# A change to a kernel

A Trainium2 kernel in Tile for eight cores. Each change is traced through the code before it is run; then its result is given, and at the end why.

## The inputs

From the reference program:

~~~python
kernel_name = 'mk_seq_postln_d1_jaxref_r8_ef3ef9'
_drawn_inputs = setup_float32
def setup_float32(seed: int=0):
    np.random.seed(seed)
    _w = jnp.asarray
    def _L0_attn_setup():
        import jax, jax.numpy as jnp
        import numpy as np
        HIDDEN = 512
        NHQ = 32
        NHKV = 8
        HEAD_DIM = HIDDEN // NHQ
        THETA = 10000.0
        def _rope(x, theta_base):
            b, h, s, d = x.shape
            inv_freq = 1.0 / theta_base ** (jnp.arange(0, d, 2, dtype=jnp.float32)[:d // 2] / d)
            freqs = jnp.arange(s, dtype=jnp.float32)[:, None] * inv_freq[None, :]
            cos = jnp.cos(freqs).astype(x.dtype)
            sin = jnp.sin(freqs).astype(x.dtype)
            x1, x2 = (x[..., :d // 2], x[..., d // 2:])
            return jnp.concatenate([x1 * cos - x2 * sin, x2 * cos + x1 * sin], axis=-1)
        key = jax.random.key(0)
        ks = jax.random.split(key, 5)
        std = 1.0 / np.sqrt(HIDDEN)
        x = jax.random.normal(ks[0], (2, 256, HIDDEN), dtype=jnp.float32)
        Wq = jax.random.normal(ks[1], (HIDDEN, HIDDEN), dtype=jnp.float32) * std
        Wk = jax.random.normal(ks[2], (HIDDEN, NHKV * HEAD_DIM), dtype=jnp.float32) * std
        Wv = jax.random.normal(ks[3], (HIDDEN, NHKV * HEAD_DIM), dtype=jnp.float32) * std
        Wo = jax.random.normal(ks[4], (HIDDEN, HIDDEN), dtype=jnp.float32) * std
        return {'x': x, 'Wq': Wq, 'Wk': Wk, 'Wv': Wv, 'Wo': Wo}
    _L0_attn_in = _L0_attn_setup()
    def _L0_ffn_setup():
        import jax, jax.numpy as jnp
        import numpy as np
        TOP_K = 2
        key = jax.random.key(0)
        k0, k1, k2 = jax.random.split(key, 3)
        B, S, D, H, E = (4, 256, 512, 512, 8)
        sc = 1.0 / np.sqrt(D).astype(np.float32)
        x = jax.random.normal(k0, (B, S, D), dtype=jnp.float32)
        W_gate = jax.random.normal(k1, (D, E), dtype=jnp.float32) * sc
        b_gate = jnp.zeros((E,), dtype=jnp.float32)
        W_e = jax.random.normal(k2, (E, D, H), dtype=jnp.float32) * sc
        b_e = jnp.zeros((E, H), dtype=jnp.float32)
        return {'x': x, 'W_gate': W_gate, 'b_gate': b_gate, 'W_e': W_e, 'b_e': b_e}
    _L0_ffn_in = _L0_ffn_setup()
    _d = {'L0_attn_x': _L0_attn_in['x'], 'L0_attn_Wq': _L0_attn_in['Wq'], 'L0_attn_Wk': _L0_attn_in['Wk'], 'L0_attn_Wv': _L0_attn_in['Wv'], 'L0_attn_Wo': _L0_attn_in['Wo'], 'L0_ffn_W_gate': _L0_ffn_in['W_gate'], 'L0_ffn_b_gate': _L0_ffn_in['b_gate'], 'L0_ffn_W_e': _L0_ffn_in['W_e'], 'L0_ffn_b_e': _L0_ffn_in['b_e']}
    _x0 = _d['L0_attn_x']
    _d['L0_attn_x'] = jax.random.normal(jax.random.fold_in(jax.random.key(0), 1), (2, 1024, 512), dtype=_x0.dtype)
    del _x0
    return _d
def setup_float32(seed=0):
    import zlib
    import numpy as np
    out = dict(_drawn_inputs(seed))
    spreads = {'L0_ffn_b_gate': (0.0, 0.1), 'L0_ffn_b_e': (0.0, 0.1)}
    factors = {}
    for name, (base, spread) in spreads.items():
        noise = np.random.default_rng([zlib.crc32(name.encode()), seed]).standard_normal(out[name].shape)
        drawn = base * np.exp(spread * noise) if base else spread * noise
        out[name] = jnp.asarray(drawn.astype(out[name].dtype))
    for name, factor in factors.items():
        out[name] = (out[name] * factor).astype(out[name].dtype)
    return out
def setup_inputs():
    return {k: jnp.asarray(v).astype(jnp.bfloat16) for k, v in setup_float32(0).items()}
~~~

## The kernel

This version passes the check below.

~~~python
from contextlib import ExitStack
import ml_dtypes
import numpy as np
import concourse.bass as bass
from concourse import mybir
from concourse.libnrt import PhysicalAddress, get_dma_mask_from_physical, logical_to_physical_core_id
BF = mybir.dt.bfloat16
F32 = mybir.dt.float32
F16 = mybir.dt.float16
ALU = mybir.AluOpType
ACTF = mybir.ActivationFunctionType
ENG = mybir.EngineType
AX = mybir.AxisListType
S, D, NH, NKV, HD, E = 1024, 512, 32, 8, 16, 8
P = 128
def input_shard_spec():
    return {"L0_attn_x": ("core_a", None, None)}
def _tables():
    inv = 1.0 / 10000.0 ** (np.arange(0, HD, 2, dtype=np.float32) / HD)
    fr = np.arange(S, dtype=np.float32)[:, None] * inv[None, :]
    cos, sin = np.cos(fr), np.sin(fr)
    cosf = np.concatenate([cos, cos], 1)
    sinf = np.concatenate([-sin, sin], 1)
    g = 32 * np.arange(4)[:, None, None] + np.arange(32)[None, None, :]
    tok = 4 * (128 * np.arange(2)[:, None, None, None] + g[None]) + np.arange(4)[None, None, :, None]
    kt = np.zeros((P, 2, 4, 4, 32), np.float32)
    for j in range(4):
        kt[32 * j:32 * j + 16] = np.moveaxis(cosf[tok], -1, 0)
        kt[32 * j + 16:32 * j + 32] = np.moveaxis(sinf[tok], -1, 0)
    qt = np.zeros((4, P, 2, 32), np.float32)
    for i in range(4):
        t = 4 * (128 * np.arange(2)[None, :] + np.arange(128)[:, None]) + i
        qt[i, :, :, :16] = cosf[t]
        qt[i, :, :, 16:] = sinf[t]
    m, j, r, g = np.ogrid[:64, :2, :4, :32]
    tm = np.stack([np.where(4 * (32 * j + g) + r <= 4 * m + i, 0.0, -1e30).reshape(64, 256) for i in range(4)])
    mk = np.zeros((4, P, 32), np.float32)
    for i in range(4):
        for r in range(4):
            for g in range(32):
                mk[i, 32 * r + g] = (4 * g + r <= 4 * np.arange(32) + i)
    return kt.reshape(P, 1024), qt.reshape(4, P, 64), mk, tm
def kernel(tc, ins, outs):
    nc = tc.nc
    x, out = ins["L0_attn_x"], outs[0]
    Wq, Wk, Wv, Wo = (ins["L0_attn_" + n] for n in ("Wq", "Wk", "Wv", "Wo"))
    Wg, bg, We, be = (ins["L0_ffn_" + n] for n in ("W_gate", "b_gate", "W_e", "b_e"))
    kt_np, qt_np, mk_np, tm_np = _tables()
    bfnp = ml_dtypes.bfloat16
    ktab_d = nc.inline_tensor(kt_np.astype(np.float16), name="ktab")
    qtab_d = nc.inline_tensor(qt_np.astype(np.float32), name="qtab")
    mask_d = nc.inline_tensor(mk_np.astype(bfnp), name="cmask")
    tmask_d = nc.inline_tensor(tm_np.astype(bfnp), name="tmaskd")
    id_np = np.concatenate([np.eye(P), np.tile(np.eye(64), (2, 1))], 1).astype(np.float32)
    id_d = nc.inline_tensor(id_np.astype(bfnp), name="ident")
    nbe_d = nc.dram_tensor("nbe_dram", [E, D], BF)
    pid = nc.partition_id()
    ii = pid & 3
    with ExitStack() as st:
        cst = st.enter_context(tc.sbuf_pool(name="cst", bufs=1))
        wk2 = st.enter_context(tc.sbuf_pool(name="wk2", bufs=2))
        ppool = st.enter_context(tc.sbuf_pool(name="pp", bufs=6))
        rpool = st.enter_context(tc.sbuf_pool(name="rp", bufs=6))
        psS = st.enter_context(tc.psum_pool(name="psS", bufs=2))
        psO = st.enter_context(tc.psum_pool(name="psO", bufs=1))
        psM = st.enter_context(tc.psum_pool(name="psM", bufs=3))
        idf = cst.tile([P, P + 64], BF, name="ident_sb")
        ident = idf[:, 0:P]
        fold = idf[:, P:P + 64]
        x_sb = [cst.tile([P, 4, D], BF, name=f"x_sb{t}") for t in range(2)]
        Wk_sb = cst.tile([P, 4, 128], BF, name="Wk_sb")
        Wv_sb = cst.tile([P, 4, 128], BF, name="Wv_sb")
        Wq_sb = cst.tile([P, 4, D], BF, name="Wq_sb")
        ktab = cst.tile([P, 2, 512], F16, name="ktab_sb")
        qtab = cst.tile([P, 2, 32], F32, name="qtab_sb")
        mask = cst.tile([P, 32], BF, name="mask_sb")
        xod = cst.tile([64, 4, D], BF, name="xod")
        ones = cst.tile([P, P], BF, name="ones")
        Wo_sb = cst.tile([P, 4, D], BF, name="Wo_sb")
        Wg_sb = cst.tile([P, 4, E], BF, name="Wg_sb")
        We_sb = cst.tile([P, E, 4, D], BF, name="We_sb")
        bgb = cst.tile([P, E], BF, name="bgb")
        bE = cst.tile([E, D], BF, name="bE")
        nbE = cst.tile([E, D], BF, name="nbE")
        nb2 = cst.tile([P, 4, D], BF, name="nb2")
        warm = cst.tile([P, 512], BF, name="warm")
        scr = cst.tile([P, 1], F32, name="scr")
        mhalf = cst.tile([P, 1], F32, name="mhalf")
        half = cst.tile([P, 1], F32, name="half")
        epsc = cst.tile([P, 1], F32, name="epsc")
        nc.vector.memset(warm[:], 0.0)
        nc.vector.memset(mhalf[:], -0.5)
        xv = x.rearrange("o (t p r) d -> (o t) p (r d)", t=2, p=P, r=4)
        nc.sync.dma_start(out=x_sb[0][:].rearrange("p r d -> p (r d)"), in_=xv[0])
        nc.scalar.dma_start(out=idf[:], in_=id_d[:, :])
        nc.scalar.dma_start(out=Wk_sb[:], in_=Wk.rearrange("(p k) n -> p k n", p=P))
        nc.sync.dma_start(out=Wq_sb[:], in_=Wq.rearrange("(p k) n -> p k n", p=P))
        nc.scalar.dma_start(out=ktab[:].rearrange("p t n -> p (t n)"), in_=ktab_d[:, :])
        nc.scalar.dma_start(out=Wv_sb[:], in_=Wv.rearrange("(p k) n -> p k n", p=P))
        nc.sync.dma_start(out=qtab[:].rearrange("p t n -> p (t n)"), in_=qtab_d[bass.ds(ii, 1), :, :].rearrange("o p n -> (o p) n"))
        nc.sync.dma_start(out=mask[:], in_=mask_d[bass.ds(ii, 1), :, :].rearrange("o p n -> (o p) n"))
        nc.sync.dma_start(out=Wo_sb[:], in_=Wo.rearrange("(p k) n -> p k n", p=P))
        nc.sync.dma_start(out=x_sb[1][:].rearrange("p r d -> p (r d)"), in_=xv[1])
        xov = x.rearrange("o (s p r) d -> p (o s) r d", s=4, p=64, r=4)
        xon = xov[:, :, bass.ds(ii, 1), :].rearrange("p s r d -> p s (r d)")
        nc.sync.dma_start(out=xod[0:64], in_=xon)
        nc.sync.dma_start(out=Wg_sb[:], in_=Wg.rearrange("(p k) n -> p k n", p=P))
        nc.sync.dma_start(out=bE[:], in_=be[:, :])
        nc.sync.dma_start(out=bgb[:], in_=bg.rearrange("(o e) -> o e", o=1).to_broadcast([P, E]))
        for e in range(E):
            nc.sync.dma_start(out=We_sb[:, e], in_=We[e].rearrange("(p k) n -> p k n", p=P))
        def warmup(n, wps=None):
            if wps is None:
                wps = psM.tile([P, 512], F32, name="wps", tag="m")[:]
            for i in range(n):
                nc.tensor.matmul(wps, lhsT=warm[:, 0:P], rhs=warm[:, 0:wps.free_size()], start=True, stop=True)
        Vaug = cst.tile([P, 8, 8, 32], BF, name="Vaug")
        WkE = cst.tile([P, 4, 8, 2, HD], BF, name="WkE")
        xT = [cst.tile([P, 4, 4, P], BF, name=f"xT{t}") for t in range(2)]
        KT = [cst.tile([P, 2, 4, P], BF, name=f"KT{t}") for t in range(2)]
        QT = [cst.tile([P, 2, 4, P], BF, name=f"QT{t}") for t in range(2)]
        WoC = cst.tile([P, 4, D], BF, name="WoC")
        mxd = cst.tile([P, 4, 64], BF, name="mxd")
        O_tok = [cst.tile([64, D], BF, name=f"O_tok{s}") for s in range(4)]
        wmean = cst.tile([P, 4], F32, name="wmean")
        pinv = cst.tile([P, 1], BF, name="pinv")
        ninv = cst.tile([P, 1], BF, name="ninv")
        xhl = cst.tile([P, 4], F32, name="xhl")
        wtree = cst.tile([P, 4, 512], F32, name="wtree")
        land = [cst.tile([64, 8, 2 if i == 0 else 1, D], BF, name=f"land{i}") for i in range(3)]
        groups = [list(range(8))]
        mine = cst.tile([1, 1], F32, name="mine")
        every = cst.tile([1, 8, 1], F32, name="every")
        good = cst.tile([1, 1], mybir.dt.int32, name="good")
        rcpA = cst.tile([64, 8, 16], F32, name="rcpA")
        nmask = cst.tile([P, 32], F32, name="nmask")
        tmask = cst.tile([64, 256], BF, name="tmask")
        shared = [l[:] for l in land]
        st_cc = st.enter_context(ExitStack())
        cc = st_cc.enter_context(tc.collective(replica_groups=groups, shared_outs=shared + [every[:]], sems=4))
        def x_tr(t, r, act):
            o = xT[t][:].rearrange("p k b (r g) -> p r k b g", r=4)
            ps = psM.tile([P, 4, P], BF, name="xps", tag="m")
            for k in range(4):
                nc.tensor.transpose(ps[:, k, :], x_sb[t][:, r, k::4], ident)
            eng = nc.scalar.copy if act else nc.vector.tensor_copy
            eng(out=o[:, r], in_=ps[:].rearrange("p k (b g) -> p k b g", b=4))
        qps, qab, qds = {}, {}, {}
        xqs_ = {}
        def xq_copy(t):
            xq = xqs_[t] = wk2.tile([P, 4, P], BF, name="xq")
            xqs = xT[t][:].rearrange("p k b (r g) -> p (k b) r g", r=4)[:, :, bass.ds(ii, 1), :]
            nc.vector.tensor_copy(out=xq[:].rearrange("p k (b g) -> p (k b) g", b=4), in_=xqs.rearrange("p c r g -> p c (r g)"))
        def q_proj(t):
            xq = xqs_[t]
            qps[t] = psM.tile([P, D], F32, name="qp", tag="m")
            for k in range(4):
                nc.tensor.matmul(qps[t][:], lhsT=xq[:, k], rhs=Wq_sb[:, k], start=k == 0, stop=k == 3)
        def q_rope(t, f):
            qa = wk2.tile([P, 16, HD], F32, name="qa")
            qb = wk2.tile([P, 16, HD], F32, name="qb")
            qd = qds[t, f] = wk2.tile([P, 4, 4, 2, HD], BF, name="qd")
            qpv = qps[t][:].rearrange("p (f h d) -> p f h d", f=2, h=16)[:, f]
            cosb = qtab[:, t, 0:16].unsqueeze(1).to_broadcast([P, 16, HD])
            s0 = qtab[:, t, 16:24].unsqueeze(1).to_broadcast([P, 16, 8])
            s1 = qtab[:, t, 24:32].unsqueeze(1).to_broadcast([P, 16, 8])
            nc.vector.tensor_tensor(out=qa[:], in0=qpv, in1=cosb, op=ALU.mult)
            nc.vector.tensor_tensor(out=qb[:, :, 0:8], in0=qpv[:, :, 8:16], in1=s0, op=ALU.mult)
            nc.vector.tensor_tensor(out=qb[:, :, 8:16], in0=qpv[:, :, 0:8], in1=s1, op=ALU.mult)
            nc.vector.tensor_tensor(out=qd[:, :, :, 0, :].rearrange("p q j d -> p j q d"),
                                    in0=qa[:].rearrange("p (j q) d -> p j q d", j=4),
                                    in1=qb[:].rearrange("p (j q) d -> p j q d", j=4), op=ALU.add)
            qdf = qd[:].rearrange("p q j c d -> p (q j) c d")
            nc.vector.tensor_copy(out=qdf[:, :, 1, :], in_=qdf[:, :, 0, :])
        def q_tr(t, f, act):
            qtp = psM.tile([P, 4, P], BF, name="qtp", tag="m")
            qdv = qds[t, f][:].rearrange("p q j c d -> p q (j c d)")
            for q in range(4):
                nc.tensor.transpose(qtp[:, q], qdv[:, q], ident)
            (nc.scalar.copy if act else nc.vector.tensor_copy)(out=QT[t][:, f], in_=qtp[:])
        def k_proj(t, hf):
            kp = psM.tile([P, 512], F32, name="kp", tag="m")
            for k in range(4):
                nc.tensor.matmul(kp[:], lhsT=WkE[:, k, 4 * hf:4 * hf + 4].rearrange("p g c d -> p (g c d)"),
                                 rhs=xT[t][:, k].rearrange("p r q -> p (r q)"), start=k == 0, stop=k == 3)
            nc.vector.tensor_tensor(out=KT[t][:, hf].rearrange("p r q -> p (r q)"), in0=kp[:], in1=ktab[:, t], op=ALU.mult)
        def v_proj(t, act=False):
            vp = psM.tile([P, 4, 128], F32, name="vp", tag="m")
            for jb in range(4):
                for k in range(4):
                    nc.tensor.matmul(vp[:, jb], lhsT=xT[t][:, k, jb], rhs=Wv_sb[:, k], start=k == 0, stop=k == 3)
            (nc.scalar.copy if act else nc.vector.tensor_copy)(out=Vaug[:, 4 * t:4 * t + 4, :, 0:16].rearrange("p j g d -> p (j g) d"),
                                  in_=vp[:].rearrange("p j (g d) -> p (j g) d", g=8))
        def wo_mean():
            src = Wo_sb[:]
            for i in range(9):
                n = 256 >> i
                nxt = wtree[:, :, 512 - 2 * n:512 - n]
                nc.gpsimd.tensor_tensor(out=nxt, in0=src[:, :, 0:n], in1=src[:, :, n:2 * n], op=ALU.add)
                src = nxt
            nc.gpsimd.tensor_scalar(out=wmean[:], in0=src.rearrange("p k o -> p (k o)"), scalar1=1.0 / D, scalar2=None, op0=ALU.mult)
        def wo_center(k):
            nc.gpsimd.tensor_tensor(out=WoC[:, k:k + 2], in0=Wo_sb[:, k:k + 2], in1=wmean[:, k:k + 2].unsqueeze(2).to_broadcast([P, 2, D]), op=ALU.subtract)
        def x_mean():
            mp = psM.tile([P, 4], F32, name="mp", tag="m")
            for s in range(4):
                for h in range(2):
                    for k in range(4):
                        nc.tensor.matmul(mp[64 * h:64 * h + 64, s:s + 1], lhsT=xqs_[s // 2][:, k, 64 * (s % 2):64 * (s % 2) + 64], rhs=ninv[:],
                                         start=k == 0, stop=k == 3)
            hi = wk2.tile([P, 4], BF, name="xhi")
            nc.vector.tensor_copy(out=hi[:], in_=mp[:])
            nc.vector.tensor_copy(out=xhl[0:64], in_=hi[0:64])
            nc.vector.tensor_tensor(out=xhl[64:128], in0=mp[64:128], in1=hi[64:128], op=ALU.subtract)
            nc.gpsimd.tensor_tensor(out=mxd[:], in0=fold.unsqueeze(1).to_broadcast([P, 4, 64]),
                                    in1=xhl[:].unsqueeze(2).to_broadcast([P, 4, 64]), op=ALU.mult)
        pts, OTt = {}, {}
        def diag_mask(eng, pt):
            pm = pt[:, :, :, 0:128].rearrange("p u q (b n) -> p (u q) b n", b=2)[:, :, :, 0:32]
            eng.tensor_tensor(out=pm, in0=pm, in1=mask[:].unsqueeze(1).unsqueeze(1).to_broadcast([P, 8, 2, 32]), op=ALU.mult)
        def scores(g, on_dve=False):
            s, hf, pr = g
            t, h = divmod(s, 2)
            q0 = 64 * h
            dgl = pr == s
            nB = 32 if dgl else 64
            w = 64 + nB
            sps = []
            for jp in range(2):
                sp = psS.tile([P, 2, 512], F32, name="sp", tag="s")
                spv = sp[:, :, 0:4 * w].rearrange("p u (q n) -> p u q n", q=4)
                sps.append(spv)
                for b in range(2):
                    j = 2 * pr + b
                    tk, jb = divmod(j, 4)
                    o0, n = (0, 64) if b == 0 else (64, nB)
                    for u in range(2):
                        jj = 2 * jp + u
                        nc.tensor.matmul(spv[:, u, :, o0:o0 + n], lhsT=KT[tk][32 * jj:32 * jj + 32, hf, jb],
                                         rhs=QT[t][32 * jj:32 * jj + 32, hf, :, q0 + 64 - n:q0 + 64], start=True, stop=True)
            pts[g] = []
            for jp in range(2):
                pt = ppool.tile([P, 2, 4, 128], BF, name="pt")
                nc.scalar.activation(out=pt[:, :, :, 0:w], in_=sps[jp], func=ACTF.Exp, scale=0.25)
                if dgl and not on_dve and jp == 0:
                    diag_mask(nc.gpsimd, pt)
                pts[g].append(pt)
        def pv(g):
            s, hf, pr = g
            nB = 32 if pr == s else 64
            if hf == 0 and pr == 0:
                OTt[s] = psO.tile([P, 2, 4, 64], F32, name="OTs")
            OT = OTt[s][:, hf]
            for b in range(2):
                j = 2 * pr + b
                o0, n = (0, 64) if b == 0 else (64, nB)
                for jj in range(4):
                    nc.tensor.matmul(OT[32 * jj:32 * jj + 32, :, 64 - n:64], lhsT=Vaug[:, j, 4 * hf + jj, :],
                                     rhs=pts[g][jj // 2][:, jj % 2, :, o0:o0 + n], start=j == 0, stop=j == 2 * s + 1)
        def o_fin(s, hf, act):
            ots = wk2.tile([P, 4, 64], BF, name="ots")
            (nc.scalar.copy if act else nc.vector.tensor_copy)(out=ots[:], in_=OTt[s][:, hf])
            def rest():
                otp = psM.tile([64, 4, 4, 32], BF, name="otp", tag="m")
                for q in range(4):
                    nc.tensor.transpose(otp[:, q].rearrange("p j c -> p (j c)"), ots[:, q], ident)
                rcp = rcpA[:, 2 * s + hf].rearrange("p (q j o) -> p q j o", q=4, o=1)
                nc.vector.reciprocal(out=rcp, in_=otp[:, :, :, 16:17])
                ov = O_tok[s][:].rearrange("p (f j q d) -> p f q j d", f=2, j=4, q=4)
                nc.vector.tensor_tensor(out=ov[:, hf], in0=otp[:, :, :, 0:16], in1=rcp.to_broadcast([64, 4, 4, 16]), op=ALU.mult)
            return rest
        def ffn(blk, tail):
            segs = (blk,)
            W = 64
            nz = E // 2
            outs_ = [slice(0, 64), slice(64, P)]
            y2 = land[0][:, 0, blk] if blk < 2 else land[blk - 1][:, 0, 0]
            v = {}
            def a():
                o2 = psM.tile([P, 4, W], BF, name="o2", tag="m")
                for i, s in enumerate(segs):
                    for k in range(4):
                        nc.tensor.transpose(o2[:, k, 64 * i:64 * i + 64], O_tok[s][:, k::4], ident[0:64, 0:64])
                v["OTn"] = wk2.tile([P, 4, W], BF, name="OTn")
                (nc.scalar.copy if tail else nc.vector.tensor_copy)(out=v["OTn"][:], in_=o2[:])
                v["sT"] = psM.tile([P, 4, W], F32, name="sT", tag="m")
            def wS():
                warmup(2, v["sT"][:].rearrange("p k w -> p (k w)"))
            def b():
                sT = v["sT"]
                for i, s in enumerate(segs):
                    cs = slice(64 * i, 64 * i + 64)
                    nc.tensor.matmul(sT[:, :, cs], lhsT=ones[:], rhs=mxd[:, s].unsqueeze(1).to_broadcast([P, 4, 64]), start=i == 0, stop=False)
                    for k in range(4):
                        nc.tensor.matmul(sT[:, k, cs], lhsT=xod[0:64, s, k::4], rhs=ident[0:64, 0:64], start=False, stop=False)
                for k in range(4):
                    for c in range(4):
                        nc.tensor.matmul(sT[:, k], lhsT=WoC[:, c, k::4], rhs=v["OTn"][:, c], start=False, stop=k == 3 and c == 3)
                xh = v["xh"] = wk2.tile([P, 2, 4, W], BF, name="xh")
                nc.vector.tensor_copy(out=xh[:, 0], in_=sT[:])
                v["sq"] = wk2.tile([P, 4, W], BF, name="sq")
                if tail:
                    nc.scalar.activation(out=v["sq"][:], in_=xh[:, 0], func=ACTF.Square)
                else:
                    nc.gpsimd.tensor_tensor(out=v["sq"][:], in0=xh[:, 0], in1=xh[:, 0], op=ALU.mult)
                nc.vector.tensor_tensor(out=xh[:, 1], in0=sT[:], in1=xh[:, 0], op=ALU.subtract)
            def gate():
                lp = v["lp"] = psM.tile([P, E + 1], F32, name="lp", tag="m")
                for k in range(4):
                    for hs in outs_:
                        nc.tensor.matmul(lp[hs, E:E + 1], lhsT=v["sq"][:, k], rhs=pinv[:], start=k == 0, stop=False)
                for a_ in range(2):
                    for k in range(4):
                        for hs in outs_:
                            nc.tensor.matmul(lp[hs, 0:E], lhsT=v["xh"][:, a_, k], rhs=Wg_sb[:, k], start=False, stop=a_ == 1 and k == 3)
                sd = v["sd"] = wk2.tile([P, 1], F32, name="sd")
                if tail:
                    nc.scalar.activation(out=sd[:], in_=lp[:, E:E + 1], func=ACTF.Sqrt, bias=epsc[:])
                else:
                    ve = wk2.tile([P, 1], F32, name="ve")
                    nc.vector.tensor_scalar(out=ve[:], in0=lp[:, E:E + 1], scalar1=1e-5, scalar2=None, op0=ALU.add)
                    nc.gpsimd.tensor_tensor(out=sd[:], in0=ve[:], in1=half[:], op=ALU.pow)
            def lg():
                lg = v["lg"] = wk2.tile([P, E], F32, name="lg")
                nc.vector.scalar_tensor_tensor(out=lg[:], in0=bgb[:], scalar=v["sd"][:], in1=v["lp"][:, 0:E], op0=ALU.mult, op1=ALU.add)
            def top2():
                lg = v["lg"]
                m8 = wk2.tile([P, 8], F32, name="m8")
                nc.vector.max(out=m8[:], in_=lg[:])
                nc.vector.memset(m8[:, 2:8], 3.0e38)
                lr = wk2.tile([P, E], F32, name="lr")
                nc.vector.match_replace(out=lr[:], in_to_replace=m8[:], in_values=lg[:], imm_value=-3.0e38)
                w = wk2.tile([P, E], F32, name="w")
                nc.vector.tensor_tensor(out=w[:], in0=lg[:], in1=lr[:], op=ALU.not_equal)
                v["wb"] = wk2.tile([W, E], BF, name="wb")
                nc.vector.tensor_scalar(out=v["wb"][:], in0=w[0:W], scalar1=v["sd"][0:W], scalar2=0.5, op0=ALU.mult, op1=ALU.mult)
                dg = v["dg"] = wk2.tile([P, nz, W], BF, name="dg")
                for h, hs in enumerate(outs_):
                    nc.gpsimd.tensor_tensor(out=dg[hs], in0=hfold[hs].unsqueeze(1).to_broadcast([64, 4, 64]),
                                            in1=w[hs, h::2].unsqueeze(2).to_broadcast([64, 4, 64]), op=ALU.mult)
            def z(p):
                if tail:
                    if p % 2 == 0:
                        v["zz", p // 2] = psS.tile([P, 2, D], F32, name="zz", tag="s")
                    zp = v["zz", p // 2][:, p % 2]
                else:
                    zp = psM.tile([P, D], F32, name="zp", tag="m")
                for k in range(4):
                    for h, hs in enumerate(outs_):
                        nc.tensor.matmul(zp[hs], lhsT=v["xh"][:, 0, k], rhs=We_sb[:, len(outs_) * p + h, k], start=k == 0, stop=k == 3)
                v["z", p] = zp if tail else zp[:]
            def r(p):
                v["r", p] = rpool.tile([P, D], BF, name="r")
                nc.vector.scalar_tensor_tensor(out=v["r", p][:], in0=nb2[:, p], scalar=v["sd"][:], in1=v["z", p],
                                               op0=ALU.mult, op1=ALU.max)
            def y(p):
                nc.tensor.matmul(v["yp"][:], lhsT=v["dg"][:, p], rhs=v["r", p][:], start=False, stop=p == nz - 1)
            def wbias():
                wtp = psM.tile([E, W], BF, name="wtp", tag="m")
                nc.tensor.transpose(wtp[:], v["wb"][:], ident[0:W, 0:W])
                wT = v["wT"] = wk2.tile([E, W], BF, name="wT")
                nc.vector.tensor_copy(out=wT[:], in_=wtp[:])
            def y0():
                yp = v["yp"] = psM.tile([W, D], F32, name="yp", tag="m")
                nc.tensor.matmul(yp[:], lhsT=v["wT"][:], rhs=bE[:], start=True, stop=False)
                for k in range(4):
                    nc.tensor.matmul(yp[:, k::4], lhsT=v["xh"][:, 0, k], rhs=ident, start=False, stop=False)
            def fin():
                yp = v["yp"]
                bs = wk2.tile([W, 6], F32, name="bs")
                mv = v["mv"] = wk2.tile([W, 2], F32, name="mv")
                v2 = wk2.tile([W, 1], F32, name="v2")
                rs = v["rs"] = wk2.tile([W, 1], F32, name="rs")
                if tail:
                    nc.vector.bn_stats(out=bs[:], in_=yp[:])
                    nc.vector.bn_aggr(out=mv[:], in_=bs[:])
                    nc.scalar.activation(out=v2[:], in_=mv[:, 1:2], func=ACTF.Sqrt, bias=v["e2"][0:W])
                    nc.vector.reciprocal(out=rs[:], in_=v2[:])
                else:
                    ysb = v["yp"] = wk2.tile([W, D], F32, name="ysb")
                    nc.scalar.copy(out=ysb[:], in_=yp[:])
            def fin1():
                mv = v["mv"]
                bs = wk2.tile([W, 6], F32, name="bs")
                nc.vector.bn_stats(out=bs[:], in_=v["yp"][:])
                nc.vector.bn_aggr(out=mv[:], in_=bs[:])
                e2()
                v2 = wk2.tile([W, 1], F32, name="v2")
                nc.vector.tensor_tensor(out=v2[:], in0=mv[:, 1:2], in1=v["e2"][0:W], op=ALU.add)
                nc.gpsimd.tensor_tensor(out=v["rs"][:], in0=v2[:], in1=mhalf[0:W], op=ALU.pow)
            def e2():
                v["e2"] = wk2.tile([P, 1], F32, name="e2")
                nc.vector.scalar_tensor_tensor(out=v["e2"][:], in0=v["sd"][:], scalar=1e-5, in1=v["sd"][:], op0=ALU.mult, op1=ALU.mult)
            def fin2():
                nc.vector.tensor_scalar(out=y2, in0=v["yp"][:], scalar1=v["mv"][:, 0:1], scalar2=v["rs"][:], op0=ALU.subtract, op1=ALU.mult)
            L = lambda f, *a_: (lambda: f(*a_))
            d = dict(e2=e2, lg=lg, wS=wS, a=a, b=b, gate=gate, top2=top2, wbias=wbias, y0=y0, fin=fin, fin1=fin1, fin2=fin2)
            for p in range(nz):
                d.update({f"z{p}": L(z, p), f"r{p}": L(r, p), f"c{p}": L(y, p)})
            return d
        ov = out.rearrange("b (c i) d -> b c i d", i=4)
        def send(k, cc, last):
            for arm in tc.SwitchCoreId([ENG.Pool, ENG.SP] + ([ENG.Activation] if last else []), n=128):
                rank = arm.logical % 8
                phys = [logical_to_physical_core_id(arm.logical - rank + r, arm.node_id_4) for r in range(8)]
                inc = sum(bin(get_dma_mask_from_physical(phys[r], phys[0])).count("1") for r in range(1, 8))
                if rank == 0:
                    cc.wait_entry_barrier(synchronizes=[land[k][:]])
                    cc.wait_inc(cc.sems[k], inc, acquire=[land[k][:]])
                    for b in range(2):
                        for u in range(land[k].shape[2]):
                            c0 = 64 * (k + 1) if k else 64 * u
                            (nc.scalar if last and b else nc.sync).dma_start(out=ov[b, c0:c0 + 64], in_=land[k][:, 4 * b:4 * b + 4, u])
                else:
                    dst = PhysicalAddress.from_phys(logical_to_physical_core_id(arm.logical - rank, arm.node_id_4))
                    cc.remote_dma(land[k][:, rank], land[k][:, 0], remote_sem=cc.sems[k], pid=dst.pnc, routing_id=dst.rid,
                                  dma_engine_mask=get_dma_mask_from_physical(arm.pa.phys, dst.phys))
        def flag():
            cl = wk2.tile([64, 8, 16], F32, name="cl")
            okb = wk2.tile([64, 8, 16], BF, name="okb")
            nc.vector.tensor_scalar(out=cl[:], in0=rcpA[:], scalar1=1e-30, scalar2=1e25, op0=ALU.max, op1=ALU.min)
            nc.vector.tensor_tensor(out=okb[:], in0=cl[:], in1=rcpA[:], op=ALU.is_equal)
            fps = psO.tile([1, 128], F32, name="OTs")
            nc.tensor.matmul(fps[:], lhsT=ones[0:64, 0:1], rhs=okb[:].rearrange("p a b -> p (a b)"), start=True, stop=True)
            nc.vector.tensor_reduce(out=mine[:], in_=fps[:], op=ALU.add, axis=AX.X)
            cc.remote_dma_broadcast_einops(every[:], mine[:], remote_sem=cc.sems[3], repeat="R p f -> S p R f")
        def spread():
            cc.wait_inc(cc.sems[3], 16, acquire=[every[:]])
            tot = wk2.tile([1, 1], F32, name="tot")
            nc.vector.tensor_reduce(out=tot[:], in_=every[:].rearrange("p a b -> p (a b)"), op=ALU.add, axis=AX.X)
            nc.vector.tensor_copy(out=good[:], in_=tot[:])
        def row_max(s, hf):
            t, h = divmod(s, 2)
            mx = wk2.tile([64, 4, 4, 1], F32, name="mx")
            for q in range(4):
                for jj in range(4):
                    hs = slice(32 * jj, 32 * jj + 32)
                    sp = psS.tile([64, 2, 512], F32, name="sp", tag="s")
                    nk = 2 * s + 2
                    for j in range(nk):
                        nc.tensor.matmul(sp[:, j // 4, 128 * (j % 4):128 * (j % 4) + 128], lhsT=QT[t][hs, hf, q, 64 * h:64 * h + 64],
                                         rhs=KT[j // 4][hs, hf, j % 4], start=True, stop=True)
                    spf = sp[:].rearrange("p a b -> p (a b)")
                    nc.vector.tensor_tensor(out=spf[:, 256 * s:256 * s + 256], in0=spf[:, 256 * s:256 * s + 256], in1=tmask[:], op=ALU.add)
                    nc.vector.tensor_reduce(out=mx[:, q, jj], in_=spf[:, 0:256 * s + 256], op=ALU.max, axis=AX.X)
            mt = wk2.tile([64, 4, 4, 32], BF, name="mt")
            nc.vector.memset(mt[:], 0.0)
            nc.vector.tensor_scalar(out=mx[:], in0=mx[:], scalar1=-1.0, scalar2=None, op0=ALU.mult)
            for c in range(3):
                nc.vector.tensor_copy(out=mt[:, :, :, c:c + 1], in_=mx[:])
                if c < 2:
                    nc.vector.tensor_tensor(out=mx[:], in0=mx[:], in1=mt[:, :, :, c:c + 1], op=ALU.subtract)
            mp = psM.tile([P, 4, 64], BF, name="mrp", tag="m")
            for q in range(4):
                nc.tensor.transpose(mp[:, q], mt[:, q].rearrange("p j c -> p (j c)"), ident[0:64, 0:64])
            mrows = wk2.tile([P, 4, 64], BF, name="mrows")
            nc.vector.tensor_copy(out=mrows[:], in_=mp[:])
            return mrows
        def safe_scores(g, mrows):
            s, hf, pr = g
            t, h = divmod(s, 2)
            q0 = 64 * h
            dgl = pr == s
            nB = 32 if dgl else 64
            pts[g] = []
            for jp in range(2):
                sp = psS.tile([P, 2, 512], F32, name="sp", tag="s")
                spv = sp[:].rearrange("p u (q n) -> p u q n", q=4)
                for u in range(2):
                    hs = slice(64 * jp + 32 * u, 64 * jp + 32 * u + 32)
                    for b in range(2):
                        tk, jb = divmod(2 * pr + b, 4)
                        o0, n = (0, 64) if b == 0 else (64, nB)
                        nc.tensor.matmul(spv[:, u, :, o0:o0 + n], lhsT=KT[tk][hs, hf, jb], rhs=QT[t][hs, hf, :, q0 + 64 - n:q0 + 64],
                                         start=b == 0, stop=False)
                        nc.tensor.matmul(spv[:, u, :, o0:o0 + n], lhsT=ones[hs], rhs=mrows[hs, :, 64 - n:64], start=False, stop=b == 1)
                    if dgl:
                        for b in range(2):
                            pm = spv[:, u, :, 64 * b:64 * b + 32]
                            nc.vector.tensor_tensor(out=pm, in0=pm, in1=nmask[:].unsqueeze(1).to_broadcast([P, 4, 32]), op=ALU.add)
                pt = ppool.tile([P, 2, 4, 128], BF, name="pt")
                for b in range(2):
                    cs = slice(64 * b, 64 * b + (64 if b == 0 else nB))
                    nc.scalar.activation(out=pt[:, :, :, cs], in_=spv[:, :, :, cs], func=ACTF.Exp, scale=0.25)
                pts[g].append(pt)
        def safe():
            nc.sync.dma_start(out=tmask[:], in_=tmask_d[bass.ds(ii, 1), :, :].rearrange("o p n -> (o p) n"))
            nc.vector.tensor_scalar(out=nmask[:], in0=mask[:], scalar1=1.0, scalar2=1e30, op0=ALU.subtract, op1=ALU.mult)
            with tc.collective(replica_groups=groups, shared_outs=shared, sems=3) as c2:
                for s in range(4):
                    for hf in range(2):
                        mrows = row_max(s, hf)
                        for pr in range(s + 1):
                            safe_scores((s, hf, pr), mrows)
                            pv((s, hf, pr))
                        o_fin(s, hf, True)()
                for k in range(4):
                    p = ffn(k, False)
                    for n in "a wS b gate lg top2 wbias y0 z0 r0 c0 z1 r1 c1 z2 r2 c2 z3 r3 c3 fin fin1 fin2".split():
                        p[n]()
                    if k:
                        send(k - 1, c2, False)
        def guard():
            v = nc.values_load(good[0:1, 0:1], min_val=0, max_val=65536)
            with tc.If(v != 65536):
                safe()
        hfold = cst.tile([P, 64], BF, name="hfold")
        grp = [(s, hf, pr) for s in range(4) for hf in range(2) for pr in range(s + 1)]
        F = [ffn(k, k == 3) for k in range(4)]
        plan = {}
        def pro(slot, *items):
            plan.setdefault(slot, []).extend([lambda f=f, a=a: f(*a) for f, *a in items])
        def ff(slot, k, names):
            plan.setdefault(slot, []).extend([F[k][n] for n in names.split()])
        pro("0a", (v_proj, 0, True), (x_tr, 1, 2, False), (x_tr, 1, 3, False), (xq_copy, 1), (wo_center, 0), (wo_center, 2), (warmup, 2))
        pro("0b", (q_proj, 1), (q_rope, 1, 0))
        pro("1a", (k_proj, 1, 0), (q_rope, 1, 1))
        pro("2a", (x_mean,), (q_tr, 1, 0, False), (warmup, 2))
        pro("3a", (k_proj, 1, 1), (q_tr, 1, 1, False))
        for slot, k, names in (
                ("2a", 0, "a"), ("3a", 0, "b"), ("4a", 0, "gate z0"), ("4b", 0, "lg r0 top2"), ("5a", 0, "z1 r1"),
                ("6a", 0, "wbias z2 r2"), ("6a", 1, "a"), ("7a", 0, "z3 r3"), ("7a", 1, "b"), ("8a", 0, "y0 c0 c1 c2 c3 fin"),
                ("9a", 1, "gate z0"), ("9b", 0, "fin1"), ("9b", 1, "lg r0 top2"), ("10b", 0, "fin2"), ("10a", 1, "z1 r1"), ("11a", 1, "wbias z2 r2"),
                ("12a", 1, "z3 r3"), ("12a", 2, "a"), ("13a", 1, "y0 c0 c1 c2 c3 fin"), ("13a", 2, "b"),
                ("14a", 2, "gate z0"), ("14b", 1, "fin1"), ("14b", 2, "lg r0 top2"), ("15b", 1, "fin2"), ("15a", 2, "z1 r1"), ("16a", 2, "wbias z2 r2"),
                ("17a", 2, "z3 r3"), ("18a", 2, "y0 c0 c1 c2 c3 fin")):
            ff(slot, k, names)
        pro("5a", (v_proj, 1, False))
        with tc.manual_schedule(engines={ENG.PE, ENG.Activation, ENG.DVE, ENG.Pool}):
            nc.scalar.activation(out=scr[:], in_=mhalf[:], func=ACTF.Exp)
            nc.gpsimd.memset(Vaug[:, :, :, 16:32], 1.0)
            nc.gpsimd.memset(ones[:], 1.0)
            nc.gpsimd.memset(half[:], 0.5)
            nc.gpsimd.memset(epsc[:], 1e-5)
            nc.gpsimd.memset(ninv[:], -1.0 / D)
            nc.gpsimd.memset(pinv[:], 1.0 / D)
            warmup(9)
            nc.gpsimd.tensor_scalar(out=hfold[:], in0=fold, scalar1=0.5, scalar2=None, op0=ALU.mult)
            wkv = Wk_sb[:].rearrange("p k (g d) -> p (k g) d", g=8)
            we_ = WkE[:].rearrange("p k g c d -> p (k g) c d")
            nc.gpsimd.tensor_copy(out=we_[:, :, 0, :], in_=wkv)
            nc.gpsimd.tensor_copy(out=we_[:, :, 1, 0:8], in_=wkv[:, :, 8:16])
            nc.gpsimd.tensor_copy(out=we_[:, :, 1, 8:16], in_=wkv[:, :, 0:8])
            wo_mean()
            for r in range(4):
                x_tr(0, r, r % 2 == 1)
            xq_copy(0)
            warmup(4)
            q_proj(0)
            q_rope(0, 0)
            k_proj(0, 0)
            warmup(2)
            q_tr(0, 0, True)
            warmup(2)
            scores(grp[0])
            q_rope(0, 1)
            k_proj(0, 1)
            x_tr(1, 0, True)
            x_tr(1, 1, True)
            q_tr(0, 1, False)
            nc.vector.tensor_scalar(out=nbE[:], in0=bE[:], scalar1=-1.0, scalar2=None, op0=ALU.mult)
            nc.sync.dma_start(out=nbe_d[:, :], in_=nbE[:])
            nbv = nbe_d[:, :].rearrange("(q h) n -> h q n", h=2)
            for h in range(2):
                nc.sync.dma_start(out=nb2[64 * h:64 * h + 64], in_=nbv[h:h + 1].to_broadcast([64, 4, D]))
            rest = []
            on_dve = (5, 15, 19)
            for i, g in enumerate(grp[:-1]):
                s, hf, pr = g
                scores(grp[i + 1], i + 1 in on_dve)
                if pr == s:
                    if i in on_dve:
                        diag_mask(nc.vector, pts[g][0])
                    diag_mask(nc.vector, pts[g][1])
                for f in plan.get(f"{i}x", []) + rest + plan.get(f"{i}a", []):
                    f()
                pv(g)
                rest = [o_fin(s, hf, True)] if pr == s else []
                for f in plan.get(f"{i}b", []):
                    f()
        def run(k, names):
            for n in names.split():
                F[k][n]()
        with tc.manual_schedule(engines={ENG.PE, ENG.Activation, ENG.DVE}):
            diag_mask(nc.vector, pts[grp[-1]][0])
            run(2, "fin1")
            send(0, cc, False)
            diag_mask(nc.vector, pts[grp[-1]][1])
            pv(grp[-1])
            rest = o_fin(3, 1, True)
            run(2, "fin2")
            nc.scalar.activation(out=scr[:], in_=epsc[:], func=ACTF.Sqrt)
            warmup(2)
            rest()
            flag()
            run(3, "a wS b z0 gate z1 lg r0 top2 e2 z2 r1")
            send(1, cc, False)
            run(3, "wbias r2 y0 z3 c0 c1 r3 c2 c3 fin fin2")
            send(2, cc, True)
            spread()
            st_cc.close()
        guard()
~~~

## The check

Each version is built for the chip and then run in the instruction-level simulator with its race detector on. The run must end, and the outputs must be finite and agree with the reference within bounds. A version can fail by a data race, a semaphore race, a deadlock, NaN or inf, wrong values, a read of memory that it has not written, or a refusal by the build. The simulator fills memory that was never written with NaN and refuses most reads of bytes that still belong to an earlier tile. Tile gives a tile its slot at its first write; tiles of one tag take their slots in the order in which the code first writes them, while other ready work may be reordered; a deadlock over slots is found when the kernel is built. The race detector takes semaphore waits and drains, with what follows from them, as order. Queue order serves between TensorE's matmuls and transposes, except in the row-tile case below; on another engine it does not order a compute instruction's write after an earlier compute instruction's read, whatever the distance. It also counts as data races, when nothing orders them, two engines on one PSUM bank and 32-partition quadrant, reads included; two matmuls from different row tiles of one tiling mode into one bank and quadrant; and two Pool instructions in which different Q7 cores both read or both write the same 16 partitions, the cores being counted from each operand's start partition. A wait on an engine's compute instruction covers its earlier compute instructions. Most reads of SBUF or PSUM bytes last written under another tensor's name are refused, padding included.

## Change 1, to the kernel above

~~~diff
--- before.py
+++ after.py
@@ -512,20 +512,23 @@
             plan.setdefault(slot, []).extend([lambda f=f, a=a: f(*a) for f, *a in items])
         def ff(slot, k, names):
             plan.setdefault(slot, []).extend([F[k][n] for n in names.split()])
-        pro("0a", (v_proj, 0, True), (x_tr, 1, 2, False), (x_tr, 1, 3, False), (xq_copy, 1), (wo_center, 0), (wo_center, 2), (warmup, 2))
-        pro("0b", (q_proj, 1), (q_rope, 1, 0))
-        pro("1a", (k_proj, 1, 0), (q_rope, 1, 1))
-        pro("2a", (x_mean,), (q_tr, 1, 0, False), (warmup, 2))
-        pro("3a", (k_proj, 1, 1), (q_tr, 1, 1, False))
+        pro("0a", (v_proj, 0, True), (x_tr, 1, 2, False), (x_tr, 1, 3, False), (xq_copy, 1), (wo_center, 0), (wo_center, 2), (warmup, 1))
+        pro("1a", (q_proj, 1), (q_rope, 1, 0), (warmup, 1))
+        pro("2a", (x_mean,), (q_rope, 1, 1), (warmup, 3))
+        ff("2a", 0, "a")
+        pro("3a", (q_tr, 1, 0, False))
         for slot, k, names in (
-                ("2a", 0, "a"), ("3a", 0, "b"), ("4a", 0, "gate z0"), ("4b", 0, "lg r0 top2"), ("5a", 0, "z1 r1"),
-                ("6a", 0, "wbias z2 r2"), ("6a", 1, "a"), ("7a", 0, "z3 r3"), ("7a", 1, "b"), ("8a", 0, "y0 c0 c1 c2 c3 fin"),
-                ("9a", 1, "gate z0"), ("9b", 0, "fin1"), ("9b", 1, "lg r0 top2"), ("10b", 0, "fin2"), ("10a", 1, "z1 r1"), ("11a", 1, "wbias z2 r2"),
-                ("12a", 1, "z3 r3"), ("12a", 2, "a"), ("13a", 1, "y0 c0 c1 c2 c3 fin"), ("13a", 2, "b"),
-                ("14a", 2, "gate z0"), ("14b", 1, "fin1"), ("14b", 2, "lg r0 top2"), ("15b", 1, "fin2"), ("15a", 2, "z1 r1"), ("16a", 2, "wbias z2 r2"),
-                ("17a", 2, "z3 r3"), ("18a", 2, "y0 c0 c1 c2 c3 fin")):
+                ("3a", 0, "b"), ("4a", 0, "z0 gate"), ("4b", 0, "lg r0 top2"), ("5a", 0, "z1 r1"),
+                ("6a", 0, "wbias z2 r2"), ("6a", 1, "a"), ("7a", 0, "z3 r3"), ("8a", 1, "b"), ("9a", 1, "z0 gate"), ("9b", 1, "lg r0 top2"),
+                ("10a", 0, "y0 c0 c1 c2 c3 fin"), ("10b", 0, "fin1"), ("11a", 1, "z1 r1"), ("11b", 0, "fin2"),
+                ("12a", 1, "wbias z2 r2"), ("12a", 2, "a"), ("13a", 1, "z3 r3"), ("13a", 2, "b"), ("14a", 1, "y0 c0 c1 c2 c3 fin"),
+                ("15a", 2, "z0 gate"), ("14b", 1, "fin1"), ("15b", 2, "lg r0 top2"), ("15b", 1, "fin2"),
+                ("16a", 2, "z1 r1"), ("17a", 2, "z2 r2"), ("18a", 2, "wbias")):
             ff(slot, k, names)
-        pro("5a", (v_proj, 1, False))
+        pro("5a", (q_tr, 1, 1, False))
+        pro("7a", (k_proj, 1, 0))
+        pro("8a", (v_proj, 1, False))
+        pro("9a", (k_proj, 1, 1))
         with tc.manual_schedule(engines={ENG.PE, ENG.Activation, ENG.DVE, ENG.Pool}):
             nc.scalar.activation(out=scr[:], in_=mhalf[:], func=ACTF.Exp)
             nc.gpsimd.memset(Vaug[:, :, :, 16:32], 1.0)
@@ -583,17 +586,25 @@
                 F[k][n]()
         with tc.manual_schedule(engines={ENG.PE, ENG.Activation, ENG.DVE}):
             diag_mask(nc.vector, pts[grp[-1]][0])
-            run(2, "fin1")
+            diag_mask(nc.vector, pts[grp[-1]][1])
             send(0, cc, False)
-            diag_mask(nc.vector, pts[grp[-1]][1])
+            run(2, "z3")
             pv(grp[-1])
+            run(2, "r3")
             rest = o_fin(3, 1, True)
+            nc.scalar.activation(out=scr[:], in_=epsc[:], func=ACTF.Sqrt)
+            run(2, "y0 c0 c1")
+            rest()
+            run(2, "c2")
+            run(3, "a")
+            flag()
+            run(2, "c3")
+            run(3, "wS")
+            run(3, "b")
+            run(2, "fin fin1")
+            run(3, "z0 gate z1 lg r0 top2 e2")
             run(2, "fin2")
-            nc.scalar.activation(out=scr[:], in_=epsc[:], func=ACTF.Sqrt)
-            warmup(2)
-            rest()
-            flag()
-            run(3, "a wS b z0 gate z1 lg r0 top2 e2 z2 r1")
+            run(3, "z2 r1")
             send(1, cc, False)
             run(3, "wbias r2 y0 z3 c0 c1 r3 c2 c3 fin fin2")
             send(2, cc, True)
~~~

### Trace

1. The diff, hunk by hunk.
 - Slot 0a: the trailing warmup goes from 2 to 1 (psM tag m).
 - q_proj(1) and q_rope(1,0) move from 0b to 1a; q_rope(1,1) moves from 1a to 2a (psM qp, wk2 qa/qb/qd).
 - q_tr(1,0) moves from 2a to 3a; q_tr(1,1) from 3a to 5a (QT[1]).
 - k_proj(1,0) moves from 1a to 7a; k_proj(1,1) from 3a to 9a (psM kp, KT[1]).
 - v_proj(1) moves from 5a to 8a (Vaug blocks 4 to 7).
 - The ffn pieces of blocks 0 to 2 are respread: b of block 1 goes to 8a, y0 of block 0 to 10a, and gate and z0 swap (psM m, wk2, rp).
 - The tail takes z3, r3, y0, c0 to c3 and fin of block 2 and interleaves them with pv, rest, flag and block 3.

2. Group numbers come first, because every moved producer has to be placed against them. `grp` lists s, then hf, then pr in range(s + 1).
 - s=0 gives 0 and 1.
 - s=1 gives 2,3 (hf 0) and 4,5 (hf 1).
 - s=2 gives 6,7,8 (hf 0) and 9,10,11 (hf 1).
 - s=3 gives 12 to 15 and 16 to 19.
 The tuple `on_dve = (5, 15, 19)` agrees: these are diagonal groups with pr == s.

3. The order within one slot i is `scores(grp[i + 1], ...)`, then the diagonal masks, then `plan.get(f"{i}x") + rest + plan.get(f"{i}a")`, then `pv(g)`, then rest and the b list. So an item in "ia" is issued after the scores of group i+1 and before the pv of group i.

4. QT[1]: is it written before its first reader? `scores` reads QT[t] with t = s // 2, so QT[1] first serves group 6 (2,0,0), whose scores are issued at the head of slot 5. q_tr(1,0) in 3a fills QT[1][:,0] earlier. The hf 1 half is first needed by group 9, at the head of slot 8, and q_tr(1,1) runs in 5a. Both halves come before their readers.

5. Q sources: q_proj(1) in 1a reads xqs_[1] from xq_copy(1) in 0a. The tile qp stays live from 1a through q_rope(1,1) in 2a; x_mean's mp rotates beside it, with warmup's wps after q_rope(1,1). Three slots of tag m hold these. qd for (1,0) and (1,1) are two live tiles in two bufs; those of t=0 were read by q_tr in the prologue.

6. Vaug: pv of group 8 (2,0,2) reads j = 4 and 5, at slot 8 after 8a. v_proj(1) is in 8a and writes `Vaug[:, 4:8, :, 0:16]`, and columns 16:32 come from the early memset. Groups 6 and 7 have j at most 3. This closes.

7. KT[1]: which group reads it first, and where is it written? In `scores`, `j = 2 * pr + b` and `tk, jb = divmod(j, 4)`. Group 6 has j = 0,1; group 7 has j = 2,3; group 8 = (2,0,2) has j = 4,5, giving tk = 1 and jb = 0,1. Its matmuls take `lhsT=KT[tk][32 * jj:32 * jj + 32, hf, jb]`, that is KT[1][:, 0, 0] and KT[1][:, 0, 1].
 They are issued by `scores(grp[i + 1])` at i = 7, at the head of slot 7. The only writer of KT[1][:, 0] is k_proj(1,0), through `out=KT[t][:, hf]`, now in "7a". By step 3, 7a is traced after the head of slot 7. Could an "x" list or a b list carry it earlier? No "7x" entry exists, and no other slot names k_proj with t = 1 and hf = 0.
 So the eight matmuls over jj for each b read bytes of KT[1] that no instruction has written at that point.

8. Could the scheduler move the write in front? The reader precedes the writer in traced order, so the dependence recorded between them is write after read: k_proj's DVE multiply must wait for the reading matmuls. PE is also under `tc.manual_schedule`, and k_proj's matmuls follow the scores on it. KT[1] has a bufs=1 slot of its own, named KT1; k_proj(1,1) in 9a is later still. No earlier data exists under that name.

9. The second half: k_proj(1,1) in 9a serves group 11 (2,1,2), whose scores are issued at the head of slot 10. That one is in time, so only the hf 0 half is one slot late. In the old plan it was written in 1a.

10. Does a slot deadlock come sooner, at the build?
 - Tag m, slots 3 to 9: qtp, then sT, then zp and lp. lp is freed by lg and zp by r0, with one slot left for otp or the next z.
 - Slot 10: yp is freed by fin's copy to ysb.
 - Tail: yp of block 2 lives from y0 to fin. Beside it otp goes, then o2 and sT come, making three; fin copies yp out before block 3's gate writes lp. Block 3's z uses psS.
 - rp: r0 to r3 of block 0 plus r0 of block 1 make five of six before 10a frees four. Block 1's four are read in 14a, before block 2's r0 in 15b.
 - wk2: xh of block 0 is last read in 10a, block 1's is written in 8a and block 2's in 13a, so two at a time. dg has the same span: 4b to 10a, 9b to 14a, 15b onward.
 No cycle is found.

11. Data of the respread ffn: a of block 0 in 2a follows `rest` of slot 1 in the list, so O_tok[0] is complete. x_mean also precedes it, so mxd is written before b in 3a. wbias of block 2 in 18a precedes y0 in the tail. send(0) reads land[0], whose two u slots come from fin2 in 11b and 15b. flag reads rcpA after rest() has filled its last row. These hold.

12. The certain fault is step 7: scores of group 8 read KT[1][:, 0, 0:2] before k_proj(1,0) writes it, on every schedule. With memory prefilled by NaN and unwritten reads refused, the read itself should be reported ahead of any NaN in the output. A refusal while building, over a tile read before its first write, is the lesser possibility. The forecast is a read of never-written memory.

Verdict before the run: it reads memory that it has not written, or goes out of bounds (chance of passing: 3 in 100).

### Result

The version read memory that it had not written, or went out of bounds.

~~~text
concourse.bass_interp.WorkerFailure: Worker process crashed during simulation: 1 (exit code 1), 2 (exit code 1), 3 (exit code 1), 4 (exit code 1), 5 (exit code 1), 6 (exit code 1), 7 (exit code 1), 8 (exit code 1)
Worker 1 raised RuntimeError: Attempt to read data for sbuf tensor KT1_174 (id: 34) accessed memory that's uninitialized
(The other workers' errors are in this exception's `raised`, and on stderr.)
~~~

## Trying a fix

Step 7 names the fault: the message's `KT1_174` is `KT[1]`, whose `[:, 0]` half group 8's scores read at the head of slot 7, before `k_proj(1, 0)` in "7a". The producer needs "6a" or earlier; "6a" is the smallest move and keeps it deferred.

~~~diff
--- before.py
+++ after.py
@@ -527,5 +527,5 @@
             ff(slot, k, names)
         pro("5a", (q_tr, 1, 1, False))
-        pro("7a", (k_proj, 1, 0))
+        pro("6a", (k_proj, 1, 0))
         pro("8a", (v_proj, 1, False))
         pro("9a", (k_proj, 1, 1))
~~~

In "6a" the multiply into `KT[1][:, 0]` precedes `scores(grp[8])`. `kp` comes after `wtp`, `zp` and `o2` have had their last readers, and block 1's `sT` is first written in "8a", so tag m has room. `KT[1][:, 1]`, both `QT[1]` halves and `Vaug` are also in time. The remaining risk is an ordering fault in the rearranged tail, which the first error hid; the recounted lifetimes show no slot fault. Chance of passing: 88 in 100.

The patched version passed the check.

The run confirms that the single move cures the fault: the check passes, the respread tail included, though no chip ran the patched version. It adds no extra order and gives up one slot of `k_proj(1, 0)`'s deferral. The cause's "needs "6a" or earlier" and "the smallest move" are false: the "6b" list also runs before the head of slot 7. The code shows no other place to mend.

## Why change 1 failed

The deciding rule is code order. Tile records dependences in the order in which the code traces the accesses, so a read traced before its write gets no wait on it; it comes first instead. Before the change the half was produced in "1a", six slots before the head that reads it. A chip would be harmed: the tensor engine would multiply whatever bytes lay there and give wrong scores (not run).

The trace in hindsight. The forecast was right, and by the true cause. Step 7 decided it, and step 8 rightly found that no dependence moves the write forward.

Step 5 is incomplete: "with warmup's wps after q_rope(1,1)" leaves out that slot 1a also ends with `(warmup, 1)`, issued after q_rope(1,0) and before q_rope(1,1), and that the `rest` run at the head of slot 2's list writes an otp while qp is still live. In step 10, "with one slot left for otp or the next z" leaves out that in 9a this slot goes to the kp of k_proj(1,1), beside zp and lp. Neither changes the finding. In step 7 the eight matmuls are the total, four values of jj for each of the two b, not eight for each b.

The patched version keeps the respread plan and the tail and passes, which bears out step 10's "No cycle is found" and the order in step 11 with k_proj(1,0) in "6a".

To carry over. When a producer is moved to a later slot in a software-pipelined plan, compute from the loop indices the first consumer of each half it writes, and remember that consumers issued one group ahead run before the slot's own items.
